# First version of a hand-synchronised DIN attention kernel: five engine programs, a software-pipelined chunk loop, and the set-up phase that feeds it

A Trainium2 kernel in raw Bass, reviewed for correctness before it was run.

## The reference

~~~python
import numpy as np
import jax
import jax.numpy as jnp
def _softmax(x, axis=-1):
    return jax.nn.softmax(x, axis=axis)
def _gelu(x):
    return jax.nn.gelu(x, approximate=True)
def _silu(x):
    return jax.nn.silu(x)
def _sigmoid(x):
    return jax.nn.sigmoid(x)
def _layernorm(x, axis=-1, eps=1e-05):
    m = jnp.mean(x, axis=axis, keepdims=True)
    v = jnp.var(x, axis=axis, keepdims=True)
    return (x - m) / jnp.sqrt(v + eps)
def _scatter_add(tgt, idx, src, axis=0):
    return tgt.at[idx].add(src)
def _segment_sum(src, seg, n):
    return jax.ops.segment_sum(src, seg, n)
kernel_name = 'mk_rec_standalone_d1_rec_r8_981db7'
def setup_inputs(seed: int=0):
    np.random.seed(seed)
    _w = jnp.asarray
    def _rec_inputs():
        import jax
        import jax.numpy as jnp
        _rk = jax.random.key(seed)
        r_query = -9.80646e-05 + 1.00041 * jax.random.normal(jax.random.fold_in(_rk, 1), (2048, 128), jnp.float32)
        r_keys = -9.97791e-05 + 0.999858 * jax.random.normal(jax.random.fold_in(_rk, 2), (2048, 200, 128), jnp.float32)
        r_mask = jax.random.randint(jax.random.fold_in(_rk, 3), (2048, 200), 0, 2, jnp.int32)
        return (r_query, r_keys, r_mask)
    r_query, r_keys, r_mask = _rec_inputs()
    def _L0_rec_setup():
        import jax, jax.numpy as jnp
        import numpy as np
        EMBED_DIM = 128
        HIDDEN_DIM = 64
        BATCH = 512
        SEQ_LEN = 200
        NEG_INF = -1000000000.0
        key = jax.random.key(seed)
        ks = jax.random.split(key, 9)
        d, h = (EMBED_DIM, HIDDEN_DIM)
        query = jax.random.normal(ks[0], (BATCH, d), dtype=jnp.float32)
        keys = jax.random.normal(ks[1], (BATCH, SEQ_LEN, d), dtype=jnp.float32)
        mask = jax.random.randint(ks[2], (BATCH, SEQ_LEN), 0, 2, dtype=jnp.int32)
        s1 = 1.0 / np.sqrt(4 * d)
        s2 = 1.0 / np.sqrt(h)
        W1 = jax.random.uniform(ks[3], (4 * d, h), jnp.float32, -s1, s1)
        b1 = jax.random.uniform(ks[4], (h,), jnp.float32, -s1, s1)
        W2 = jax.random.uniform(ks[5], (h, h), jnp.float32, -s2, s2)
        b2 = jax.random.uniform(ks[6], (h,), jnp.float32, -s2, s2)
        W3 = jax.random.uniform(ks[7], (h, 1), jnp.float32, -s2, s2)
        b3 = jax.random.uniform(ks[8], (1,), jnp.float32, -s2, s2)
        return {'query': query, 'keys': keys, 'mask': mask, 'W1': W1, 'b1': b1, 'W2': W2, 'b2': b2, 'W3': W3, 'b3': b3}
    _L0_rec_all = _L0_rec_setup()
    _L0_rec_in = {k: v for k, v in _L0_rec_all.items() if k in ('W1', 'b1', 'W2', 'b2', 'W3', 'b3')}
    del _L0_rec_all
    return {'r_query': r_query, 'r_keys': r_keys, 'r_mask': r_mask, 'L0_rec_W1': _L0_rec_in['W1'], 'L0_rec_b1': _L0_rec_in['b1'], 'L0_rec_W2': _L0_rec_in['W2'], 'L0_rec_b2': _L0_rec_in['b2'], 'L0_rec_W3': _L0_rec_in['W3'], 'L0_rec_b3': _L0_rec_in['b3']}
def reference(r_query, r_keys, r_mask, L0_rec_W1, L0_rec_b1, L0_rec_W2, L0_rec_b2, L0_rec_W3, L0_rec_b3):
    import jax
    import jax.numpy as jnp
    def _L0_rec_ref(query, keys, mask, W1, b1, W2, b2, W3, b3):
        import jax, jax.numpy as jnp
        import numpy as np
        EMBED_DIM = 128
        HIDDEN_DIM = 64
        BATCH = 512
        SEQ_LEN = 200
        NEG_INF = -1000000000.0
        q = jnp.broadcast_to(query[:, None, :], keys.shape)
        att_input = jnp.concatenate([q, keys, q - keys, q * keys], axis=-1)
        h1 = jax.nn.relu(jnp.einsum('bsk,kh->bsh', att_input, W1) + b1)
        h2 = jax.nn.relu(jnp.einsum('bsh,hg->bsg', h1, W2) + b2)
        scores = (jnp.einsum('bsg,go->bso', h2, W3) + b3)[..., 0]
        scores = jnp.where(mask == 0, NEG_INF, scores)
        weights = jax.nn.softmax(scores, axis=-1)
        output = jnp.einsum('bs,bsd->bd', weights, keys)
        return output
    y = _L0_rec_ref(r_query, r_keys, r_mask, L0_rec_W1, L0_rec_b1, L0_rec_W2, L0_rec_b2, L0_rec_W3, L0_rec_b3)
    return y
_drawn_inputs = setup_inputs
def setup_inputs(seed=0):
    import zlib
    import numpy as np
    out = dict(_drawn_inputs(seed))
    spreads = {}
    factors = {'L0_rec_b1': 8.0, 'L0_rec_b2': 2.989}
    for name, (base, spread) in spreads.items():
        noise = np.random.default_rng([zlib.crc32(name.encode()), seed]).standard_normal(out[name].shape)
        drawn = base * np.exp(spread * noise) if base else spread * noise
        out[name] = jnp.asarray(drawn.astype(out[name].dtype))
    for name, factor in factors.items():
        out[name] = (out[name] * factor).astype(out[name].dtype)
    return out
~~~

## The kernel

A first version; none has passed the check yet.

The kernel streams 128 chunks of 16 batch items through an eight-slot key ring and computes the three-layer attention MLP, a masked softmax and the weighted key sum, all in fp32. It folds the concatenated input into a per-item weight `w1[3]*q + w_key` plus a per-item bias, so that layer 1 is one matmul per item. Transposes, layers 1 to 3, softmax and the weighted sum run at staggered steps, ordered by counting semaphores. Constants, the transposed query and the mask are prepared once before the loop.

~~~python
from contextlib import ExitStack
import concourse.bass as bass
from concourse import mybir
from concourse.alu_op_type import AluOpType as ALU
F32 = mybir.dt.float32
I32 = mybir.dt.int32
U8 = mybir.dt.uint8
ACT = mybir.ActivationFunctionType
AX = mybir.AxisListType
P = 128
NEG_INF = -1000000000.0
def din_attention(nc, query, keys, mask, w1, b1, w2, b2, w3, b3, out):
    B, S, D = keys.shape
    H = w2.shape[0]
    CB = 16
    TOK = CB * S
    J = TOK // P
    R = P // CB
    NCH = B // CB
    GC = 2
    NG = NCH // GC
    RING = 8
    GI = RING // GC
    ITERS = NCH // RING
    Q = 4
    QR = CB // Q
    PAIRS = QR // 2
    QT = QR * S // 2
    TSPLIT = [4, 4, 4, 4, 3, 3, 3]
    NT = len(TSPLIT)
    TSTART = [sum(TSPLIT[:t]) for t in range(NT)]
    LAST = NCH + 5
    assert D == P and R * J == S and sum(TSPLIT) == J and 2 * H == P
    keys_c = keys.rearrange("(n i) s d -> n (i s d)", i=CB).rearrange("n (p f) -> n p f", p=P)
    mask_g = mask.rearrange("(h g c q v) s -> h q c v g s", h=2, c=GC, q=Q, v=QR)
    out_g = out.rearrange("(g c i) d -> g c i d", c=GC, i=CB)
    with ExitStack() as ctx:
        def sb(name, shape, dt=F32):
            return ctx.enter_context(nc.sbuf_tensor(name, shape, dt))
        def ps(name):
            return ctx.enter_context(nc.psum_tensor(name, [P, 512], F32))
        def sem(name):
            return ctx.enter_context(nc.semaphore(name))
        ring = sb("ring", [P, RING, J * D])
        kt = sb("kt", [P, 2, J, P])
        we = sb("we", [P, 2, CB, H])
        h1 = sb("h1", [P, 2, QT])
        h2 = sb("h2", [P, 2, CB // 2, S])
        qt = sb("qt", [P, B])
        bias1 = sb("bias1", [P, B // 2])
        w1_sb = sb("w1_sb", [P, 4, H])
        w_key = sb("w_key", [P, H])
        w_query = sb("w_query", [P, H])
        w2_sb = sb("w2_sb", [P, P])
        w3_col = sb("w3_col", [P, 1])
        w3_sb = sb("w3_sb", [P, GC * PAIRS, 32])
        b1_sb = sb("b1_sb", [P, 1])
        b2_sb = sb("b2_sb", [P, 1])
        b3_sb = sb("b3_sb", [P, 1])
        ident = sb("ident", [P, P])
        own = sb("own", [P, CB])
        dropped = sb("dropped", [P, NG, S], U8)
        neg = sb("neg", [P, S])
        sc = sb("sc", [P, 2, S])
        pr = sb("pr", [P, 2, S])
        nmax = sb("nmax", [P, 2])
        rsum = sb("rsum", [P, 2])
        rinv = sb("rinv", [P, 2])
        pn = sb("pn", [P, 2, GC, J])
        pw = sb("pw", [P, 2, GC, J, CB])
        oh = sb("oh", [P, D])
        osb = sb("osb", [P, 2, D])
        q_nat = h2[:, :, :, :].rearrange("p a b s -> p (a b s)")[:, 0:B // P * D].rearrange(
            "p (n d) -> p n d", d=D)
        mstage = ring[:, RING - 4:RING, :].rearrange("p a f -> p (a f)").bitcast(I32)[:, :].rearrange(
            "p (g s) -> p g s", s=S)
        ps_t = [ps("ps_t0"), ps("ps_t1")]
        ps_1 = [ps("ps_10"), ps("ps_11")]
        ps_2 = [ps("ps_20"), ps("ps_21")]
        ps_s = ps("ps_s")
        ps_o = ps("ps_o")
        query_loaded = sem("query_loaded")
        weights_loaded = sem("weights_loaded")
        stage_cleared = sem("stage_cleared")
        mask_loaded = sem("mask_loaded")
        mask_done = sem("mask_done")
        keys_loaded = [sem(f"keys_loaded{i}") for i in range(RING)]
        consts = sem("consts")
        pool_chain = sem("pool_chain")
        w1_ready = sem("w1_ready")
        q_transposed = sem("q_transposed")
        q_copied = sem("q_copied")
        qw_done = sem("qw_done")
        bias1_ready = sem("bias1_ready")
        t_done = sem("t_done")
        kt_copied = sem("kt_copied")
        we_ready = sem("we_ready")
        we_mult = sem("we_mult")
        l1_done = sem("l1_done")
        relu1_done = sem("relu1_done")
        l2_done = sem("l2_done")
        relu2_done = sem("relu2_done")
        l3_done = sem("l3_done")
        scores_copied = sem("scores_copied")
        masked = sem("masked")
        max_ready = sem("max_ready")
        exp_done = sem("exp_done")
        rinv_ready = sem("rinv_ready")
        probs_ready = sem("probs_ready")
        spread = [sem(f"spread{i}") for i in range(2)]
        pw_ready = sem("pw_ready")
        out_done = sem("out_done")
        half_copied = sem("half_copied")
        out_ready = sem("out_ready")
        stored = [sem(f"stored{i}") for i in range(2)]
        def wait(eng, s, it, per, const):
            v = it * per + const
            if not isinstance(v, int) or v > 0:
                eng.wait_ge(s, v)
        def steps(eng, body):
            for sl in range(RING):
                body(0, sl)
            with eng.Fori(1, ITERS) as it:
                for sl in range(RING):
                    body(it, sl)
            for sl in range(LAST - NCH):
                body(ITERS, sl)
        def real(it, off, n, per):
            return not isinstance(it, int) or 0 <= it * per + off < n
        block = ctx.enter_context(nc.Block())
        @block.sync
        def _(sp):
            sp.dma_start(q_nat, query.rearrange("(n p) d -> p n d", p=P)).then_inc(query_loaded, 16)
            sp.dma_start(w1_sb[:, :, :], w1.rearrange("(b d) h -> d b h", d=D)).then_inc(query_loaded, 16)
            def load(it, sl):
                sp.dma_start(ring[:, sl, :], keys_c[it * RING + sl]).then_inc(keys_loaded[sl], 16)
            for sl in range(RING - 4):
                load(0, sl)
            sp.wait_ge(stage_cleared, 1)
            for half in range(2):
                for q in range(Q):
                    for c in range(GC):
                        p0 = 32 * q + QR * c
                        sp.dma_start(mstage[p0:p0 + QR, half * NG // 2:(half + 1) * NG // 2, :],
                                     mask_g[half, q, c]).then_inc(mask_loaded, 16)
            sp.wait_ge(mask_done, 1)
            for sl in range(RING - 4, RING):
                load(0, sl)
            def store(it, gl):
                par = gl % 2
                wait(sp, out_ready, it, GI, gl + 1)
                for c in range(GC):
                    sp.dma_start(out_g[it * GI + gl, c], osb[32 * c:32 * c + CB, par, :]).then_inc(stored[par], 16)
            def group(it, gl, load_next, store_last):
                par = gl % 2
                wait(sp, probs_ready, it, GI, gl + 1)
                wait(sp, pw_ready, it, GI, gl - 1)
                for q in range(Q):
                    for c in range(GC):
                        p0 = 32 * q + QR * c
                        sp.dma_start(pn[32 * q:32 * q + 32, par, c, :],
                                     pr[p0:p0 + QR, par, :].rearrange("v (r j) -> v r j", j=J)
                                     ).then_inc(spread[par], 16)
                if store_last:
                    store(it, gl - 1)
                if load_next:
                    wait(sp, out_done, it, GI, gl + 1)
                    for c in range(GC):
                        load(it + 1, GC * gl + c)
            for gl in range(GI):
                group(0, gl, True, gl > 0)
            with sp.Fori(1, ITERS - 1) as it:
                for gl in range(GI):
                    group(it, gl, True, True)
            for gl in range(GI):
                group(ITERS - 1, gl, False, True)
            store(ITERS - 1, GI - 1)
            for par in range(2):
                sp.wait_ge(stored[par], 16 * GC * NG // 2)
        @block.gpsimd
        def _(pool):
            nc.gpsimd.memset(ident[:, :], 0.0).then_inc(pool_chain, 1)
            nc.gpsimd.memset(own[:, :], 1.0).then_inc(pool_chain, 1)
            pool.wait_ge(pool_chain, 2)
            nc.gpsimd.affine_select(out=ident[:, :], in_=ident[:, :], compare_op=ALU.not_equal, fill=1.0,
                                    base=0, pattern=[[-1, P]], channel_multiplier=1).then_inc(consts, 1)
            nc.gpsimd.affine_select(out=own[:, :], in_=own[:, :], compare_op=ALU.is_ge, fill=0.0,
                                    base=0, pattern=[[-R, CB]], channel_multiplier=1).then_inc(pool_chain, 1)
            pool.wait_ge(pool_chain, 3)
            nc.gpsimd.affine_select(out=own[:, :], in_=own[:, :], compare_op=ALU.is_ge, fill=0.0,
                                    base=R - 1, pattern=[[R, CB]], channel_multiplier=-1).then_inc(pool_chain, 1)
            pool.wait_ge(pool_chain, 4)
            pool.wait_ge(w1_ready, 2)
            pool.wait_ge(q_copied, 4)
            def weights(it, off):
                par = off % 2
                if isinstance(it, int):
                    qc = qt[:, (it * RING + off) * CB:(it * RING + off + 1) * CB]
                else:
                    qc = qt[:, bass.ds(it * (RING * CB) + off * CB, CB)]
                wait(pool, l1_done, it, RING * Q, Q * (off - 1))
                nc.gpsimd.tensor_tensor(we[:, par], w1_sb[:, 3:4, :].to_broadcast([P, CB, H]),
                                        qc.unsqueeze(2).to_broadcast([P, CB, H]), ALU.mult).then_inc(we_mult, 1)
                wait(pool, we_mult, it, RING, off + 1)
                nc.gpsimd.tensor_tensor(we[:, par], we[:, par], w_key[:, :].unsqueeze(1).to_broadcast([P, CB, H]),
                                        ALU.add).then_inc(we_ready, 1)
            def spread_probs(it, gl, par):
                wait(pool, spread[par], it, GI // 2 * 16 * Q * GC, (gl // 2 + 1) * 16 * Q * GC)
                wait(pool, out_done, it, GI, gl - 1)
                for c in range(GC):
                    ins = nc.gpsimd.tensor_tensor(pw[:, par, c], pn[:, par, c, :].unsqueeze(2).to_broadcast([P, J, CB]),
                                                  own[:, :].unsqueeze(1).to_broadcast([P, J, CB]), ALU.mult)
                ins.then_inc(pw_ready, 1)
            def body(it, sl):
                if real(it, sl, NCH, RING):
                    weights(it, sl)
                gl = (sl - 4) // GC
                if sl % GC == 0 and real(it, gl, NG, GI):
                    spread_probs(it, gl, gl % 2)
            steps(pool, body)
        @block.scalar
        def _(act):
            act.dma_start(w2_sb[0:H, 0:H], w2).then_inc(weights_loaded, 16)
            act.dma_start(w2_sb[H:P, H:P], w2).then_inc(weights_loaded, 16)
            for half in range(2):
                p0 = half * H
                act.dma_start(w3_col[p0:p0 + H, :], w3).then_inc(weights_loaded, 16)
                act.dma_start(b1_sb[p0:p0 + H, :], b1.rearrange("(h a) -> h a", a=1)).then_inc(weights_loaded, 16)
                act.dma_start(b2_sb[p0:p0 + H, :], b2.rearrange("(h a) -> h a", a=1)).then_inc(weights_loaded, 16)
            act.dma_start(b3_sb[:, :], b3.rearrange("(h a) -> h a", a=1).to_broadcast([P, 1])).then_inc(weights_loaded, 16)
            act.wait_ge(weights_loaded, 16 * 9)
            for n in range(B // 2 // 512):
                act.wait_ge(qw_done, n + 1)
                nc.scalar.activation(bias1[:, 512 * n:512 * (n + 1)], ps_1[n % 2][:, :], ACT.Identity,
                                     bias=b1_sb[:, :]).then_inc(bias1_ready, 1)
            act.wait_ge(bias1_ready, B // 2 // 512)
            def relu1(it, off, qd):
                m = Q * off + qd
                wait(act, l1_done, it, RING * Q, m + 1)
                wait(act, l2_done, it, RING * Q, m - 1)
                for u in range(PAIRS):
                    if isinstance(it, int):
                        pair = (it * RING * Q + m) * PAIRS + u
                        bias = bias1[:, pair:pair + 1]
                    else:
                        bias = bias1[:, bass.ds(it * (RING * Q * PAIRS) + m * PAIRS + u, 1)]
                    ins = nc.scalar.activation(h1[:, m % 2, u * S:(u + 1) * S], ps_1[m % 2][:, u * S:(u + 1) * S],
                                               ACT.Relu, bias=bias)
                ins.then_inc(relu1_done, 1)
            def relu2(it, m):
                wait(act, l2_done, it, RING * Q, m + 1)
                off = m // Q
                if m % Q == 0:
                    wait(act, l3_done, it, RING, off - 1)
                nc.scalar.activation(h2[:, off % 2, PAIRS * (m % Q):PAIRS * (m % Q + 1), :],
                                     ps_2[m % 2][:, 0:QT].rearrange("p (u s) -> p u s", s=S),
                                     ACT.Relu, bias=b2_sb[:, :]).then_inc(relu2_done, 1)
            def copy_scores(it, gl):
                wait(act, l3_done, it, RING, GC * (gl + 1))
                wait(act, exp_done, it, GI, gl - 1)
                nc.scalar.activation(sc[:, gl % 2, :].rearrange("p (r j) -> p r j", j=J),
                                     ps_s[:, 0:S].rearrange("p (j r) -> p r j", r=R),
                                     ACT.Identity, bias=b3_sb[:, :]).then_inc(scores_copied, 1)
            def exps(it, gl):
                par = gl % 2
                wait(act, max_ready, it, GI, gl + 1)
                wait(act, spread[par], it, GI // 2 * 16 * Q * GC, (gl // 2) * 16 * Q * GC)
                nc.scalar.activation(pr[:, par, :], sc[:, par, :], ACT.Exp, bias=nmax[:, par:par + 1],
                                     accum_out=rsum[:, par:par + 1]).then_inc(exp_done, 1)
            def copy_half(it, gl):
                wait(act, out_done, it, GI, gl + 1)
                wait(act, out_ready, it, GI, gl)
                nc.scalar.activation(oh[0:32 + CB, :], ps_o[64:96 + CB, 0:D], ACT.Copy).then_inc(half_copied, 1)
            def body(it, sl):
                for qd in range(Q):
                    if real(it, sl - 1, NCH, RING):
                        relu1(it, sl - 1, qd)
                    m = Q * (sl - 1) + qd - 1
                    if real(it, m, NCH * Q, RING * Q):
                        relu2(it, m)
                    gl = (sl - 3) // GC
                    if sl % GC == 1 and real(it, gl, NG, GI):
                        if qd == 1:
                            copy_scores(it, gl)
                        if qd == 2:
                            exps(it, gl)
                    gl = (sl - 6) // GC
                    if sl % GC == 0 and qd == 0 and real(it, gl, NG, GI):
                        copy_half(it, gl)
            steps(act, body)
        @block.tensor
        def _(pe):
            pe.wait_ge(consts, 1)
            pe.wait_ge(query_loaded, 32)
            for n in range(B // P // 4):
                if n >= 2:
                    pe.wait_ge(q_copied, n - 1)
                for t in range(4):
                    mm = pe.transpose(ps_t[n % 2][:, t * P:(t + 1) * P], q_nat[:, 4 * n + t, :], ident[:, :])
                mm.then_inc(q_transposed, 1)
            pe.wait_ge(w1_ready, 2)
            pe.wait_ge(q_copied, B // P // 4)
            for n in range(B // 2 // 512):
                for half in range(2):
                    mm = pe.matmul(ps_1[n % 2][half * H:(half + 1) * H, :], w_query[:, :],
                                   qt[:, 1024 * n + half:1024 * (n + 1):2], start=True, stop=True)
                mm.then_inc(qw_done, 1)
            pe.wait_ge(bias1_ready, B // 2 // 512)
            pe.wait_ge(weights_loaded, 16 * 9)
            pe.wait_ge(consts, 4)
            def transposes(it, sl, t):
                n = NT * sl + t
                if t == 0:
                    pe.wait_ge(keys_loaded[sl], (it + 1) * 16)
                wait(pe, kt_copied, it, RING * NT, n - 1)
                for a in range(TSPLIT[t]):
                    j = TSTART[t] + a
                    mm = pe.transpose(ps_t[n % 2][:, a * P:(a + 1) * P], ring[:, sl, j * D:(j + 1) * D], ident[:, :])
                mm.then_inc(t_done, 1)
            def layer1(it, off, qd):
                m = Q * off + qd
                if qd == 0:
                    wait(pe, kt_copied, it, RING * NT, NT * (off + 1))
                    wait(pe, we_ready, it, RING, off + 1)
                wait(pe, relu1_done, it, RING * Q, m - 1)
                for u in range(PAIRS):
                    for half in range(2):
                        i = QR * qd + 2 * u + half
                        mm = pe.matmul(ps_1[m % 2][half * H:(half + 1) * H, u * S:(u + 1) * S],
                                       we[:, off % 2, i, :], kt[:, off % 2, :, R * i:R * (i + 1)],
                                       start=True, stop=True)
                mm.then_inc(l1_done, 1)
            def layer2(it, m):
                wait(pe, relu1_done, it, RING * Q, m + 1)
                wait(pe, relu2_done, it, RING * Q, m - 1)
                pe.matmul(ps_2[m % 2][:, 0:QT], w2_sb[:, :], h1[:, m % 2, :],
                          start=True, stop=True).then_inc(l2_done, 1)
            def layer3(it, off):
                wait(pe, relu2_done, it, RING * Q, Q * (off + 1))
                c = off % GC
                if c == 0:
                    wait(pe, scores_copied, it, GI, off // GC)
                for u in range(PAIRS):
                    for q in range(Q):
                        mm = pe.matmul(ps_s[32 * q:32 * q + 32, 0:S], w3_sb[:, PAIRS * c + u, :],
                                       h2[:, off % 2, PAIRS * q + u, :],
                                       start=(c == 0 and u == 0), stop=(c == GC - 1 and u == PAIRS - 1))
                mm.then_inc(l3_done, 1)
            def weighted_sum(it, gl, js):
                par = gl % 2
                if js[0] == 0:
                    wait(pe, pw_ready, it, GI, gl + 1)
                    wait(pe, out_ready, it, GI, gl)
                for j in js:
                    for c in range(GC):
                        p0 = 64 * (j % 2) + 32 * c
                        slot = (GC * gl + c) % RING
                        mm = pe.matmul(ps_o[p0:p0 + CB, 0:D], pw[:, par, c, j, :], ring[:, slot, j * D:(j + 1) * D],
                                       start=(j < 2), stop=(j >= J - 2))
                if js[-1] == J - 1:
                    mm.then_inc(out_done, 1)
            TQ = [[0, 1], [2, 3], [4, 5], [6]]
            JQ = [range(0, 7), range(7, 13), range(13, 19), range(19, J)]
            def body(it, sl):
                for qd in range(Q):
                    if real(it, sl, NCH, RING):
                        for t in TQ[qd]:
                            transposes(it, sl, t)
                    if real(it, sl - 1, NCH, RING):
                        layer1(it, sl - 1, qd)
                    m = Q * (sl - 1) + qd - 1
                    if real(it, m, NCH * Q, RING * Q):
                        layer2(it, m)
                    if qd == 1 and real(it, sl - 2, NCH, RING):
                        layer3(it, sl - 2)
                    gl = (sl - 5) // GC
                    if sl % GC == 1 and real(it, gl, NG, GI):
                        weighted_sum(it, gl, JQ[qd])
            steps(pe, body)
        @block.vector
        def _(dve):
            nc.vector.memset(ring[:, RING - 4:RING, :].rearrange("p a f -> p (a f)"), 0.0).then_inc(stage_cleared, 1)
            nc.vector.memset(w2_sb[0:H, H:P], 0.0).then_inc(consts, 1)
            nc.vector.memset(w2_sb[H:P, 0:H], 0.0).then_inc(consts, 1)
            nc.vector.memset(w3_sb[:, :, :], 0.0).then_inc(w1_ready, 1)
            nc.vector.memset(neg[:, :], NEG_INF)
            nc.vector.memset(ps_o[:, :], 0.0)
            dve.wait_ge(query_loaded, 32)
            nc.vector.tensor_tensor(w_query[:, :], w1_sb[:, 0, :], w1_sb[:, 2, :], ALU.add)
            nc.vector.tensor_tensor(w_key[:, :], w1_sb[:, 1, :], w1_sb[:, 2, :], ALU.subtract).then_inc(w1_ready, 1)
            for n in range(B // P // 4):
                dve.wait_ge(q_transposed, n + 1)
                nc.vector.tensor_copy(qt[:, 512 * n:512 * (n + 1)], ps_t[n % 2][:, :]).then_inc(q_copied, 1)
            dve.wait_ge(weights_loaded, 16 * 9)
            dve.wait_ge(w1_ready, 1)
            for c in range(GC):
                for u in range(PAIRS):
                    for half in range(2):
                        col = QR * c + 2 * u + half
                        ins = nc.vector.tensor_copy(w3_sb[half * H:(half + 1) * H, PAIRS * c + u, col:col + 1],
                                                    w3_col[half * H:(half + 1) * H, :])
            ins.then_inc(consts, 1)
            dve.wait_ge(mask_loaded, 16 * 2 * Q * GC)
            nc.vector.tensor_scalar(dropped[:, :, :], mstage, 0, None, ALU.is_equal).then_inc(mask_done, 1)
            def copy_keys(it, sl, t):
                n = NT * sl + t
                wait(dve, t_done, it, RING * NT, n + 1)
                if t == 0:
                    wait(dve, l1_done, it, RING * Q, Q * (sl - 1))
                w = TSPLIT[t]
                nc.vector.tensor_copy(kt[:, sl % 2, TSTART[t]:TSTART[t] + w, :],
                                      ps_t[n % 2][:, 0:w * P].rearrange("p (a b) -> p a b", b=P)).then_inc(kt_copied, 1)
            def mask_and_max(it, gl):
                par = gl % 2
                wait(dve, scores_copied, it, GI, gl + 1)
                if isinstance(it, int):
                    drop = dropped[:, it * GI + gl, :]
                else:
                    drop = dropped[:, bass.ds(it * GI + gl, 1), :].rearrange("p a s -> p (a s)")
                nc.vector.copy_predicated(sc[:, par, :], drop, neg[:, :]).then_inc(masked, 1)
                wait(dve, masked, it, GI, gl + 1)
                nc.vector.tensor_reduce(nmax[:, par:par + 1], sc[:, par, :], AX.X, ALU.max, negate=True).then_inc(max_ready, 1)
            def normalize(it, gl):
                par = gl % 2
                wait(dve, exp_done, it, GI, gl + 1)
                nc.vector.reciprocal(rinv[:, par:par + 1], rsum[:, par:par + 1]).then_inc(rinv_ready, 1)
                wait(dve, rinv_ready, it, GI, gl + 1)
                nc.vector.tensor_scalar(pr[:, par, :], pr[:, par, :], rinv[:, par:par + 1], None,
                                        ALU.mult).then_inc(probs_ready, 1)
            def add_halves(it, gl):
                par = gl % 2
                wait(dve, half_copied, it, GI, gl + 1)
                wait(dve, stored[par], it, GI // 2 * 16 * GC, (gl // 2) * 16 * GC)
                nc.vector.tensor_tensor(osb[0:32 + CB, par, :], ps_o[0:32 + CB, 0:D], oh[0:32 + CB, :],
                                        ALU.add).then_inc(out_ready, 1)
            def body(it, sl):
                for t in range(NT):
                    if real(it, sl, NCH, RING):
                        copy_keys(it, sl, t)
                    gl = (sl - 6) // GC
                    if t == 1 and sl % GC == 0 and real(it, gl, NG, GI):
                        add_halves(it, gl)
                    gl = (sl - 3) // GC
                    if t == 5 and sl % GC == 1 and real(it, gl, NG, GI):
                        mask_and_max(it, gl)
                if sl % GC == 1 and real(it, (sl - 3) // GC, NG, GI):
                    normalize(it, (sl - 3) // GC)
            steps(dve, body)
_INS = ["r_query", "r_keys", "r_mask", "L0_rec_W1", "L0_rec_b1", "L0_rec_W2", "L0_rec_b2", "L0_rec_W3", "L0_rec_b3"]
def kernel(**inputs):
    import numpy as _np
    import concourse.bacc as _bacc
    from concourse import mybir as _mybir
    from concourse.bass_utils import run_bass_kernel_spmd as _run
    nc = _bacc.Bacc("TRN2", target_bir_lowering=False, num_devices=1)
    arrays, args = {}, []
    for name in _INS:
        a = _np.ascontiguousarray(inputs[name])
        arrays[f"in_{name}"] = a
        args.append(nc.dram_tensor(f"in_{name}", a.shape, _mybir.dt.from_np(a.dtype), kind="ExternalInput").ap())
    b, _, d = inputs["r_keys"].shape
    out = nc.dram_tensor("out_0", (b, d), _mybir.dt.float32, kind="ExternalOutput").ap()
    din_attention(nc, *args, out)
    r = _run(nc, [arrays], core_ids=[0])
    return r.results[0]["out_0"]
~~~

## The check

The check is the build for the chip, then a run in the instruction-level simulator with its race detector on. The run must end, and the outputs must be finite and agree with the reference within bounds. The ways it can end:

A. it passes
B. a data race: two accesses to the same memory (SBUF, PSUM or DRAM) that nothing orders, a PSUM bank conflict among them
C. a semaphore race: a wait that different increments can meet, or an increment or clear that is not ordered with a wait and can change what the wait sees
D. deadlock or hang: instructions wait on each other for ever, whether the build finds the cycle, the simulator stops, or the run times out
E. NaN or inf turns up in an output or on the way
F. wrong values: finite, but they differ from the reference by more than the check allows
G. a read of memory that was never written or still holds another tile's data, or an access out of bounds
H. the build refuses the kernel: no space, an operand or instruction that the hardware rules do not allow, or a check of the builder such as low-precision accumulation
I. the chip stops the program with an error

## The review, before the run

**Space.** The SBUF tensors total about 188 KiB per partition, under the roughly 208 KiB usable. PSUM uses all eight banks. `mstage` needs 64·200 = 12800 words, exactly four ring slots. `q_nat` needs 2048 of the 3200 words in `h2`.

**Layouts.** Partition p of a chunk holds item p//8, with s = (p%8)·25 + j. Layer 1 columns come out as (j r), and `copy_scores` restores (r j). The `bias1` column is chunk·8 + 2·qd + u, matching the stride-2 query matmul. Score row 32q + 4c + 2u + half equals the mask staging row 32q + 4c + v. The `pn` spread sends row v, block r to partition 32q + 8v + r, as `own` expects.

**PSUM.** Layer 3 opens one group per 32-partition quadrant. The weighted sum uses quadrant 2·(j%2)+c, with starts at j = 0, 1 and stops at j = 23, 24. The Trainium skill's PSUM page says a start clears bits per bank and quadrant, so these groups do not disturb one another. Rows 16–31 of each `ps_o` quadrant come from `memset(ps_o)`.

**Bank reuse.** `ps_t` waits on `kt_copied` n-1, `ps_1` on `relu1_done` m-1, and `ps_2` on `relu2_done` m-1. `ps_s` waits on `scores_copied`, and `ps_o` on `out_ready`. Each proves that the previous reader has finished.

**SBUF reuse.**
- `kt` and `we` wait for layer 1 of chunk-2; `h2` waits for `l3_done`.
- `pr` waits for `spread`, and `pn` for `pw_ready` g-1.
- `pw` waits for `out_done`, and `osb` for `stored`.
- Ring slots reload only after `out_done`.

**Counts.** `weights_loaded` gets 9·16, `mask_loaded` 16·16, `spread` 128 per group and parity, and `stored` ends at 1024. Negative offsets floor correctly: gl = -1 gives it·256 for `spread`. The tail steps 128–132 finish chunk 127 and group 63.

**DMA semaphores in flight.** A parity's next `spread` batch cannot start before the previous total has been seen, because it needs `pw_ready`. `exps` waits for the old total before it enables the new batch.

**Deadlock.** At odd step T, DVE waits for scores after copy 5. ACT supplies them from PE quarter 1, which does not need copy 6. SP waits for `out_done` of group g at step 2g+5, and those reloads are first needed at 2g+8. No cycle was found.

**Numerics.** Unused score rows are entirely dropped, so they give exp(0) and a sum of 200. No NaN arises.

**Least trusted place: `consts`.** Two unordered engines increment it. Pool adds one after the `ident` `affine_select`. DVE adds one after each of `memset(w2_sb[0:H, H:P], 0.0).then_inc(consts, 1)` and its twin, and one after the `w3_sb` copies.

`pe.wait_ge(consts, 4)` is sound because 4 is the total. PE's first line is `pe.wait_ge(consts, 1)`, and it guards the first transposes, which read `ident`. Either Pool's increment or a `w2_sb` memset can satisfy it.

Nothing orders DVE's memsets behind Pool's `ident` or behind PE's wait. `query_loaded` covers only two SP loads and says nothing about Pool.

Timing hides this. DVE first clears 12800 words of ring, about 13 µs at one per cycle, while Pool should finish `ident` much sooner. Values would therefore probably be right in the run. A detector that asks which increments can meet a wait should still object. One that reasons only about memory might instead report the `ident` read, or nothing.

The other partial waits are single-producer. `pool_chain` is all Pool, and `w1_ready` is all DVE in program order.

**Build risks.** The spread DMA has a [32, 25] destination and a [4, 8, 25] source. The ACT bias uses a loop-register offset. Both look plausible, but nothing shown settles either.

Chances: A 0.19, B 0.09, C 0.52, D 0.03, E 0.01, F 0.03, G 0.02, H 0.10, I 0.01.

Forecast: C

## The result

The version failed with a semaphore race.

~~~text
SemaphoreRace: PE (I-1548) waits for semaphore $113 consts >= 1, which can be met by DVE (I-3428) (incremented it to 1) and also by Pool (I-366) (incremented it to 3): on hardware the wait may pass after either.
~~~

## The repair

A later version passed the same check. Against the failing version:

~~~diff
--- before.py
+++ after.py
@@ -60,6 +60,7 @@
         ident = sb("ident", [P, P])
         own = sb("own", [P, CB])
         dropped = sb("dropped", [P, NG, S], U8)
+        drop = sb("drop", [P, 2, S], U8)
         neg = sb("neg", [P, S])
         sc = sb("sc", [P, 2, S])
         pr = sb("pr", [P, 2, S])
@@ -85,6 +86,7 @@
         mask_loaded = sem("mask_loaded")
         mask_done = sem("mask_done")
         keys_loaded = [sem(f"keys_loaded{i}") for i in range(RING)]
+        ident_ready = sem("ident_ready")
         consts = sem("consts")
         pool_chain = sem("pool_chain")
         w1_ready = sem("w1_ready")
@@ -96,6 +98,7 @@
         kt_copied = sem("kt_copied")
         we_ready = sem("we_ready")
         we_mult = sem("we_mult")
+        drop_ready = sem("drop_ready")
         l1_done = sem("l1_done")
         relu1_done = sem("relu1_done")
         l2_done = sem("l2_done")
@@ -132,10 +135,12 @@
         def _(sp):
             sp.dma_start(q_nat, query.rearrange("(n p) d -> p n d", p=P)).then_inc(query_loaded, 16)
             sp.dma_start(w1_sb[:, :, :], w1.rearrange("(b d) h -> d b h", d=D)).then_inc(query_loaded, 16)
-            def load(it, sl):
-                sp.dma_start(ring[:, sl, :], keys_c[it * RING + sl]).then_inc(keys_loaded[sl], 16)
+            def index(v):
+                return v if isinstance(v, int) else sp.snap(v)
+            def load(n, sl):
+                sp.dma_start(ring[:, sl, :], keys_c[n]).then_inc(keys_loaded[sl], 16)
             for sl in range(RING - 4):
-                load(0, sl)
+                load(sl, sl)
             sp.wait_ge(stage_cleared, 1)
             for half in range(2):
                 for q in range(Q):
@@ -145,16 +150,18 @@
                                      mask_g[half, q, c]).then_inc(mask_loaded, 16)
             sp.wait_ge(mask_done, 1)
             for sl in range(RING - 4, RING):
-                load(0, sl)
+                load(sl, sl)
             def store(it, gl):
                 par = gl % 2
+                g = index(it * GI + gl)
                 wait(sp, out_ready, it, GI, gl + 1)
                 for c in range(GC):
-                    sp.dma_start(out_g[it * GI + gl, c], osb[32 * c:32 * c + CB, par, :]).then_inc(stored[par], 16)
+                    sp.dma_start(out_g[g, c], osb[32 * c:32 * c + CB, par, :]).then_inc(stored[par], 16)
             def group(it, gl, load_next, store_last):
                 par = gl % 2
                 wait(sp, probs_ready, it, GI, gl + 1)
-                wait(sp, pw_ready, it, GI, gl - 1)
+                if not load_next:
+                    wait(sp, pw_ready, it, GI, gl - 1)
                 for q in range(Q):
                     for c in range(GC):
                         p0 = 32 * q + QR * c
@@ -164,9 +171,10 @@
                 if store_last:
                     store(it, gl - 1)
                 if load_next:
+                    n = [index((it + 1) * RING + GC * gl + c) for c in range(GC)]
                     wait(sp, out_done, it, GI, gl + 1)
                     for c in range(GC):
-                        load(it + 1, GC * gl + c)
+                        load(n[c], GC * gl + c)
             for gl in range(GI):
                 group(0, gl, True, gl > 0)
             with sp.Fori(1, ITERS - 1) as it:
@@ -183,7 +191,7 @@
             nc.gpsimd.memset(own[:, :], 1.0).then_inc(pool_chain, 1)
             pool.wait_ge(pool_chain, 2)
             nc.gpsimd.affine_select(out=ident[:, :], in_=ident[:, :], compare_op=ALU.not_equal, fill=1.0,
-                                    base=0, pattern=[[-1, P]], channel_multiplier=1).then_inc(consts, 1)
+                                    base=0, pattern=[[-1, P]], channel_multiplier=1).then_inc(ident_ready, 1)
             nc.gpsimd.affine_select(out=own[:, :], in_=own[:, :], compare_op=ALU.is_ge, fill=0.0,
                                     base=0, pattern=[[-R, CB]], channel_multiplier=1).then_inc(pool_chain, 1)
             pool.wait_ge(pool_chain, 3)
@@ -211,9 +219,20 @@
                     ins = nc.gpsimd.tensor_tensor(pw[:, par, c], pn[:, par, c, :].unsqueeze(2).to_broadcast([P, J, CB]),
                                                   own[:, :].unsqueeze(1).to_broadcast([P, J, CB]), ALU.mult)
                 ins.then_inc(pw_ready, 1)
+            def take_mask(it, gl):
+                if isinstance(it, int):
+                    part = dropped[:, it * GI + gl, :]
+                else:
+                    part = dropped[:, bass.ds(it * GI + gl, 1), :].rearrange("p a s -> p (a s)")
+                if isinstance(it, int) and it == 0 and gl == 0:
+                    pool.wait_ge(mask_done, 1)
+                wait(pool, masked, it, GI, gl - 1)
+                nc.gpsimd.tensor_copy(drop[:, gl % 2, :], part).then_inc(drop_ready, 1)
             def body(it, sl):
                 if real(it, sl, NCH, RING):
                     weights(it, sl)
+                    if sl % GC == 1:
+                        take_mask(it, sl // GC)
                 gl = (sl - 4) // GC
                 if sl % GC == 0 and real(it, gl, NG, GI):
                     spread_probs(it, gl, gl % 2)
@@ -290,7 +309,7 @@
             steps(act, body)
         @block.tensor
         def _(pe):
-            pe.wait_ge(consts, 1)
+            pe.wait_ge(ident_ready, 1)
             pe.wait_ge(query_loaded, 32)
             for n in range(B // P // 4):
                 if n >= 2:
@@ -307,7 +326,7 @@
                 mm.then_inc(qw_done, 1)
             pe.wait_ge(bias1_ready, B // 2 // 512)
             pe.wait_ge(weights_loaded, 16 * 9)
-            pe.wait_ge(consts, 4)
+            pe.wait_ge(consts, 3)
             def transposes(it, sl, t):
                 n = NT * sl + t
                 if t == 0:
@@ -412,12 +431,7 @@
                                       ps_t[n % 2][:, 0:w * P].rearrange("p (a b) -> p a b", b=P)).then_inc(kt_copied, 1)
             def mask_and_max(it, gl):
                 par = gl % 2
-                wait(dve, scores_copied, it, GI, gl + 1)
-                if isinstance(it, int):
-                    drop = dropped[:, it * GI + gl, :]
-                else:
-                    drop = dropped[:, bass.ds(it * GI + gl, 1), :].rearrange("p a s -> p (a s)")
-                nc.vector.copy_predicated(sc[:, par, :], drop, neg[:, :]).then_inc(masked, 1)
+                nc.vector.copy_predicated(sc[:, par, :], drop[:, par, :], neg[:, :]).then_inc(masked, 1)
                 wait(dve, masked, it, GI, gl + 1)
                 nc.vector.tensor_reduce(nmax[:, par:par + 1], sc[:, par, :], AX.X, ALU.max, negate=True).then_inc(max_ready, 1)
             def normalize(it, gl):
@@ -435,6 +449,9 @@
                                         ALU.add).then_inc(out_ready, 1)
             def body(it, sl):
                 for t in range(NT):
+                    if t == 5 and sl % GC == 1 and real(it, (sl - 3) // GC, NG, GI):
+                        wait(dve, scores_copied, it, GI, (sl - 3) // GC + 1)
+                        wait(dve, drop_ready, it, GI, (sl - 3) // GC + 1)
                     if real(it, sl, NCH, RING):
                         copy_keys(it, sl, t)
                     gl = (sl - 6) // GC
~~~

## Which parts matter

Each of these was run through the same check:

- only the part of the repair at lines 63 to 88 (from `neg = sb("neg", [P, S])`) of the failing version: failed with a semaphore race, as before
- only the part of the repair at lines 99 to 138 (from `l1_done = sem("l1_done")`) of the failing version: failed with a semaphore race, as before
- the repair without its part at lines 148 to 169 (from `load(0, sl)`) of the failing version: gave wrong values ("output 0 (2048, 128): relative error 1.393e+00 (under 2e-2 is asked for); farthest at (395, 124): -0.21162372827529907 for 0.4440334439277649")
- the repair without its part at lines 217 to 293 (from `gl = (sl - 4) // GC`) of the failing version: failed with a data race ("RaceCondition: Single-core race (core 0) / READ(ident) without proper synchronization with prior op WRITE(ident) which is Pool instruction #8, but this READ is only synchronized with Pool instructions through #4. / Prior Instruction I-360 :  PL TensorScalarAffineSelect out=[dt.float32@ident_set:[[128, 128], [1, 128]]] in=[R[Pool_val_1065353216_361], dt.float32@ident_set:[[128, 128], [1, 128]]] base=0 pattern=[[-1, 128]] channel_multiplier=1 compare_op=AluOpType.not_equal fill_value=nan  update:S[ident_ready]++1")
- the repair without its part at lines 310 to 438 (from `pe.wait_ge(consts, 4)`) of the failing version: deadlocked ("DeadlockException: Deadlock detected! / simulate(): machine quiescent with 34 timeline(s) still parked — deadlock: /   core 0 I-1607: parked on SemWait { wait: SyncWait { sync_type: semaphore, id: 114, ant_name: Some("consts"), wait_mode: sem_ge_imm, wait_value: Some(4), wait_reg: None }, receive_overhead_ns: 12 }")

## Why

**The fault.** One counter, `consts`, carries facts from two engines. Pool raises it once, when the second instruction on `ident` finishes: `compare_op=ALU.not_equal, fill=1.0, ... .then_inc(consts, 1)`. DVE raises it three times: after `nc.vector.memset(w2_sb[0:H, H:P], 0.0)`, after `nc.vector.memset(w2_sb[H:P, 0:H], 0.0)`, and after the last `w3_sb` copy.

PE opens with `pe.wait_ge(consts, 1)`. It then transposes the query with `ident[:, :]` as an operand, so it needs Pool's increment in particular. The value 1 cannot say whose increment arrived. Nothing orders the two DVE memsets after Pool's `affine_select` or after PE's wait.

**The message.** DVE's I-3428 took `consts` to 1, and Pool's I-366 took it to 3. In DVE's program order the first two increments are the `w2_sb` memsets, so by this count both landed before Pool's. The wait could therefore pass while `ident` was unfinished. `pe.wait_ge(query_loaded, 32)` does not help, because only two SP loads raise that semaphore.

The later `pe.wait_ge(consts, 4)` is sound. Four is the total of all increments, so the order in which they arrive does not matter.

**The lines that cure it.** There are four, and they belong together.
- `ident_ready = sem("ident_ready")` adds a counter.
- Pool's `affine_select` on `ident` now increments it.
- PE's first wait becomes `pe.wait_ge(ident_ready, 1)`.
- `pe.wait_ge(consts, 3)` replaces the 4, since only DVE's three increments remain.

This is a cure and does not merely silence the check. `ident_ready` has one producer and one increment, so passing the wait proves that `ident` is written.

**What the part runs show.**
- Only lines 63 to 88 declares `drop` and `ident_ready` but uses neither, and the race stays. Only lines 99 to 138 leaves all `consts` lines alone, and the race stays.
- Without lines 217 to 293, PE keeps `consts >= 1` while Pool signals `ident_ready`. The semaphore race is gone, since `consts` is now all DVE. The underlying hazard appears as a data race on `READ(ident)`. This is the clearest evidence that a DVE increment does not cover `ident`.
- Without lines 310 to 438, PE still waits for 4. Pool's increment has moved, and DVE can supply only three, so PE parks on `consts` with wait value 4. This is a shortage of increments, not a cycle.
- Without lines 148 to 169, the wrong values come from a half-applied edit. The new `load(n, sl)` takes a chunk number, but the old callers still pass `0` and `it + 1`. Row 395 lies in chunk 24 = 3·8 + 0, and the old caller with `it` = 2 would load chunk 3 into that slot. The failing version computed `keys_c[it * RING + sl]`, so this run shows no fault in it.

**Lines that have nothing to do with it.** These are the `index`/`snap` changes, the chunk-number form of `load`, and the `drop`/`take_mask`/`drop_ready` path with the moved `scores_copied` wait. The narrowed `pw_ready` wait on SP is also unrelated. In `load_next` groups it was implied, because the previous group had already waited for an `out_done` that follows that `pw_ready`.

**Not settled.** The four lines alone were not run, so whether the failing version hides a second fault behind this one is open. Nor is it shown whether PE actually read an unfinished `ident` in the failing run.

## On a chip

It could do harm: if a `w2_sb` memset raises `consts` before Pool finishes `ident`, PE may transpose the query with an incomplete identity, which spoils `qt` and everything built on it, and nothing in the kernel would report it. This rests on the code and on the Trainium skill's "Trainium Architecture — The Big Picture", which says that engines run in parallel and synchronise only through semaphores. Whether the timing would occur on a real device was not run.

## The review in hindsight

The review named the right lines and the right letter. The deciding step was "Either Pool's increment or a `w2_sb` memset can satisfy it", reached by listing every producer of `consts` and separating the wait for the total (4) from the partial wait (1). Its remark that a memory-only detector "might instead report the `ident` read" is in line with the run without lines 217 to 293, where Pool no longer raises `consts`.

One passage was wrong: "Timing hides this. DVE first clears 12800 words of ring ... while Pool should finish `ident` much sooner." It assumed a duration for Pool's two memsets and its `affine_select` without any figure for them. The message has Pool taking `consts` to 3, so both DVE memsets were counted first. The conclusion "Values would therefore probably be right in the run" lost its stated ground; the missing order between the engines was already enough for the forecast.

## What to carry to other kernels

For every semaphore, list all the engines that increment it. If there is more than one unordered producer, check each wait below the full total, because a smaller value may not say which producer arrived. Give each fact that is needed early its own semaphore, and when an increment moves, work out again every wait that counted it: one left at the old total cannot be met, and one left at a smaller value may pass without that fact. Do not rest the order of two engines on a guess about which is faster.
